# A change to a kernel

A Trainium2 kernel in raw Bass. Each change is traced through the code before it is run; then its result is given, and at the end why.

## The inputs

The reference program's inputs, by name, type and shape:

~~~text
L0_attn_x: float32 [8, 512, 128]
L0_attn_time_maa_x: float32 [1, 1, 128]
L0_attn_time_maa: float32 [4, 1, 1, 128]
L0_attn_time_maa_w1: float32 [128, 128]
L0_attn_time_maa_w2: float32 [4, 128, 32]
L0_attn_time_decay: float32 [1, 1, 128]
L0_attn_time_decay_w1: float32 [64, 128]
L0_attn_time_decay_w2: float32 [128, 64]
L0_attn_time_aaaaa: float32 [1, 1, 128]
L0_attn_time_aaa_w1: float32 [16, 128]
L0_attn_time_aaa_w2: float32 [128, 16]
L0_attn_time_kkk_w1: float32 [16, 128]
L0_attn_time_kkk_w2: float32 [128, 16]
L0_attn_gate_w1: float32 [128, 128]
L0_attn_gate_w2: float32 [128, 128]
L0_attn_time_misc_a: float32 [1, 1, 128]
L0_attn_ma_w1: float32 [16, 128]
L0_attn_ma_w2: float32 [128, 16]
L0_attn_time_misc_k: float32 [1, 1, 128]
L0_attn_mk_w1: float32 [16, 128]
L0_attn_mk_w2: float32 [128, 16]
L0_attn_receptance: float32 [128, 128]
L0_attn_key_w: float32 [128, 128]
L0_attn_value: float32 [128, 128]
L0_attn_output: float32 [128, 128]
L0_attn_ln_w: float32 [128]
L0_attn_ln_b: float32 [128]
L0_attn_time_faaaa: float32 [128]
L0_ffn_Wr: float32 [48, 128]
L0_ffn_W1: float32 [48, 4, 128, 128]
L0_ffn_b1: float32 [48, 4, 128]
L0_ffn_W2: float32 [48, 4, 128, 32]
L0_ffn_b2: float32 [48, 4, 32]
L1_attn_Wq: float32 [256, 128]
L1_attn_Wk: float32 [256, 128]
L1_attn_Wv: float32 [128, 128]
L1_attn_Wo: float32 [128, 128]
L1_ffn_Wg: float32 [128, 8]
L1_ffn_W1: float32 [8, 128, 512]
L1_ffn_b1: float32 [8, 512]
L1_ffn_W2: float32 [8, 512, 128]
L1_ffn_b2: float32 [8, 128]
L2_attn_qkv_w: float32 [128, 384]
L2_attn_qkv_b: float32 [384]
L2_attn_out_w: float32 [128, 128]
L2_attn_out_b: float32 [128]
L2_attn_g_attn: float32 [128]
L2_attn_b_attn: float32 [128]
L2_attn_g1: float32 [128]
L2_attn_b1: float32 [128]
L2_attn_g2: float32 [128]
L2_attn_b2: float32 [128]
L2_attn_w_ctx: float32 [128, 128]
L2_attn_w_x: float32 [128, 128]
L2_attn_b_inl: float32 [128]
L2_attn_ff_w1: float32 [128, 512]
L2_attn_ff_b1: float32 [512]
L2_attn_ff_w2: float32 [512, 128]
L2_attn_ff_b2: float32 [128]
L2_ffn_w1_w: float32 [512, 128]
L2_ffn_w1_s: float32 [512]
L2_ffn_w2_w: float32 [512, 128]
L2_ffn_w2_s: float32 [512]
L2_ffn_h1_w: float32 [512, 512]
L2_ffn_h1_s: float32 [512]
L2_ffn_h2_w: float32 [512, 512]
L2_ffn_h2_s: float32 [512]
L2_ffn_w3_w: float32 [128, 512]
L2_ffn_w3_s: float32 [128]
L3_attn_W_in: float32 [128, 812]
L3_attn_W_out: float32 [256, 128]
L3_attn_dt_bias: float32 [4]
L3_attn_B_bias: float32 [4, 128]
L3_attn_C_bias: float32 [4, 128]
L3_attn_B_norm_w: float32 [128]
L3_attn_C_norm_w: float32 [128]
L3_attn_D: float32 [4]
L3_ffn_Wq: float32 [128, 128]
L3_ffn_Wk: float32 [128, 128]
L3_ffn_Wv: float32 [128, 128]
L3_ffn_Wo: float32 [128, 128]
L3_ffn_Wff: float32 [128, 128]
~~~

## The kernel

This version passes the check below. Parts that the changes do not touch are left out, as marked.

~~~python
from contextlib import ExitStack
import numpy as np
import concourse.bass as bass
from concourse import mybir
F32 = mybir.dt.float32
BF16 = mybir.dt.bfloat16
U32 = mybir.dt.uint32
I32 = mybir.dt.int32
ALU = mybir.AluOpType
ACT = mybir.ActivationFunctionType
AX = mybir.AxisListType
B, T, C = 8, 512, 128
NT = B * T
NB = T // 128
# ... lines 15 to 17 left out
def sems(nc, ctx, tag, names, lanes=1):
    made = {n: [nc.alloc_semaphore(f"{tag}_{n}{a}") for a in range(lanes)] for n in names.split()}
    ctx.callback(clear, nc, [s for lane in made.values() for s in lane])
# ... lines 21 to 29 left out
        ps = ctx.enter_context(nc.psum_tensor(f"n{layer}_ps", [128, 2 * L, T], F32))
# ... lines 31 to 81 left out
def rwkv_pre_phase(nc, K):
    XN, cst, W, Qd = K["XN"], K["cst"], K["w0"], K["Qd"]
    KK, EW, BB, KV, VV, RR, BON, GG = range(8)
    with ExitStack() as ctx:
        S = sems(nc, ctx, "rp", "diff xxx mixps mix delta xf lowps lowr low hips hev kksq z "
                 "lateps a ma mk nrm az ez lz w ew wm km f1 f2 k2 kn rn kkn b vps v k3 rk bonps q stored", LANES)
        ps = ctx.enter_context(nc.psum_tensor("rp_ps", [128, LANES, 4, T], F32))
# ... lines 89 to 177 left out
        def _(pe):
            with pe.Fori(0, IT) as i:
# ... lines 180 to 214 left out
                for a in range(LANES):
                    pe.wait_ge(S["a"][a], i + 1)
                    pe.matmul(ps[:, a, 0, :], W("value"), xf[:, a, 3, :],
# ... lines 218 to 268 left out
def scan_and_experts_phase(nc, K):
# ... lines 270 to 272 left out
    H, N = 16, 8
# ... lines 274 to 279 left out
    with ExitStack() as ctx:
        S = sems(nc, ctx, "rs", "loaded vk steps yprod y stored", LANES)
# ... lines 282 to 296 left out
        before = ctx.enter_context(nc.sbuf_tensor("rs_before", [128, N, N], F32))
        outer = ctx.enter_context(nc.sbuf_tensor("rs_outer", [128, N, N], F32))
        X = sems(nc, ctx, "ex", "w xg idx fetched tps xgt hps h yps y added", EL)
# ... lines 300 to 313 left out
        def load(sp, i, a):
            for q in range(6):
                sp.dma_start(land[:, a, q], Qh[q, :, :, bass.ds((i * LANES + a) * CH, CH)]).then_inc(S["loaded"][a], 16)
# ... lines 317 to 331 left out
        def _(g):
            def pairs(i, a):
                g.wait_ge(S["loaded"][a], 96 * (i + 1))
# ... lines 335 to 341 left out
            def products(i, a, first):
                g.wait_ge(Q["beta"][1 - a], i + a)
                kk, b, b_last = land[:, a, KK], land[:, a, BB], land[:, 1 - a, BB, :, CH - 1:CH]
                if first:
# ... lines 346 to 448 left out
        def _(v):
# ... lines 450 to 454 left out
            with v.Fori(0, IT) as i:
                for a in range(LANES):
                    v.wait_ge(S["vk"][a], i + 1)
                    v.wait_ge(Q["beta"][a], i + 1)
                    v.wait_ge(S["loaded"][a], 96 * (i + 1))
# ... lines 460 to 520 left out
def rwkv_out_phase(nc, K):
# ... lines 522 to 525 left out
    with ExitStack() as ctx:
        S = sems(nc, ctx, "ro", "loaded mean cent sq var std rstd yn ynb yb o sps s", L)
        ps = ctx.enter_context(nc.psum_tensor("ro_ps", [128, L, 2, T], F32))
# ... lines 529 to 532 left out
        def _(sp):
            with sp.Fori(0, IT) as i:
                for a in range(L):
                    sp.wait_ge(S["sps"][a], i)
                    sp.dma_start(y[:, a, 0, :], Yv[i * L + a]).then_inc(S["loaded"][a], 16)
                    sp.dma_start(y[:, a, 1:3, :], Qd[6:8, i * L + a].rearrange("q c t -> c q t")).then_inc(S["loaded"][a], 16)
        @block.tensor
        def _(pe):
            with pe.Fori(0, IT) as i:
                for a in range(L):
                    pe.wait_ge(S["loaded"][a], 32 * (i + 1))
# ... lines 544 to 586 left out
def route_phase(nc, K):
# ... lines 588 to 590 left out
    with ExitStack() as ctx:
# ... lines 592 to 595 left out
        xs = ctx.enter_context(nc.sbuf_tensor("rt_xs", [128, 2, T], F32))
# ... lines 597 to 659 left out
def choice_phase(nc, K):
    cst, IDX, WGT, best, at = K["cst"], K["IDX"], K["WGT"], K["BEST"], K["AT"]
    H = K["LOG"].shape[0]
    half = lambda a: slice(64 * a, 64 * a + E)
    with ExitStack() as ctx:
        P = sems(nc, ctx, "ch", "atf turned side flipped at2 val first diff gated rows neg e rsum w cols idx")
# ... lines 666 to 672 left out
        first = ctx.enter_context(nc.sbuf_tensor("ch_first", [128, E], F32))
# ... lines 674 to 696 left out
        def _(v):
# ... lines 698 to 701 left out
            v.tensor_tensor(first[:], t[:, 0, half(0)], fps[:, 0, :], ALU.is_ge).then_inc(P["first"], 1)
# ... lines 703 to 706 left out
            v.wait_ge(P["first"], 1)
            v.wait_ge(P["diff"], 1)
            v.tensor_tensor(diff[:], diff[:], first[:], ALU.mult).then_inc(P["gated"], 1)
# ... lines 710 to 719 left out
def collect_phase(nc, K):
    GX, cst, Acc = K["GX"], K["cst"], K["Acc"]
    Av = Acc.rearrange("(b j p) c -> b p j c", p=128, j=NB)
    with ExitStack() as ctx:
        S = sems(nc, ctx, "co", "loaded tps g", LANES)
# ... lines 725 to 728 left out
        def _(sp):
            with sp.Fori(0, B // LANES) as i:
                for a in range(LANES):
                    sp.wait_ge(S["tps"][a], i)
                    sp.dma_start(acc[:, a], Av[i * LANES + a]).then_inc(S["loaded"][a], 16)
        @block.tensor
        def _(pe):
            with pe.Fori(0, B // LANES) as i:
                for a in range(LANES):
                    pe.wait_ge(S["loaded"][a], 16 * (i + 1))
# ... lines 739 to 750 left out
def choose_phase(nc, K):
# ... lines 752 to 754 left out
    with ExitStack() as ctx:
        S = sems(nc, ctx, "ch", "logps score", LANES)
# ... lines 757 to 769 left out
        def _(pe):
            with pe.Fori(0, IT) as i:
                for a in range(LANES):
                    pe.wait_ge(S["score"][a], i)
# ... lines 774 to 782 left out
        def _(act):
            with act.Fori(0, IT) as i:
                for a in range(LANES):
                    act.wait_ge(S["logps"][a], i + 1)
                    act.activation(rows[:, bass.ds((i * LANES + a) * T, T)], lps[0:E1, a, :],
                                   ACT.Sigmoid).then_inc(S["score"][a], 1)
        @block.sync
        def _(sp):
            for a in range(LANES):
                sp.wait_ge(S["score"][a], IT)
# ... lines 793 to 835 left out
def ffn1_phase(nc, K):
    XN, GX, W, Gd = K["XN"], K["GX"], K["w1"], K["Gd"]
    F = 4
    with ExitStack() as ctx:
        S = sems(nc, ctx, "f1", "gates used x")
        H = sems(nc, ctx, "f1h", "ps act yps t", E1)
# ... lines 842 to 849 left out
        loaded = sems(nc, ctx, "f1l", "loaded")["loaded"]
        block = ctx.enter_context(nc.Block())
        @block.sync
        def _(sp):
            sp.dma_start(w1[:], K["A"]["f1_w1"].rearrange("e d f -> d e f")).then_inc(loaded, 16)
            sp.dma_start(w2[:], K["A"]["f1_w2"].rearrange("e (f p) c -> p e f c", p=128)).then_inc(loaded, 16)
# ... lines 856 to 861 left out
        def _(pe):
            pe.wait_ge(loaded, 32)
# ... lines 864 to 913 left out
def inertia_phase(nc, K):
# ... lines 915 to 918 left out
    with ExitStack() as ctx:
# ... lines 920 to 922 left out
        R = sems(nc, ctx, "inr", "pre u t v xs", L)
        HF = sems(nc, ctx, "inf", "ps h used", L)
        ps = ctx.enter_context(nc.psum_tensor("in_ps", [128, L, 2, T], F32))
# ... lines 926 to 932 left out
        def _(pe):
            with pe.Fori(0, IT) as i:
# ... lines 935 to 941 left out
                for k in range(ITERS):
                    for a in range(L):
                        if k:
                            pe.wait_ge(R["u"][a], i * ITERS + k)
                            pe.wait_ge(R["v"][a], i * ITERS + k)
                            pe.matmul(ps[:, a, 0, :], step_x[:], vel[:, a, :], start=False,
                                      stop=(k == ITERS - 1), skip_group_check=True).then_inc(R["pre"][a], 1)
# ... lines 949 to 953 left out
                        pe.matmul(ps[:, a, 0, :], W("w_x"), xs[:, a, :], start=False, stop=False,
                                  skip_group_check=True).then_inc(R["pre"][a], 1)
# ... lines 956 to 976 left out
        def _(act):
            with act.Fori(0, IT) as i:
# ... lines 979 to 987 left out
                for k in range(ITERS):
                    for a in range(L):
                        act.wait_ge(R["pre"][a], i * ITERS + k + 1)
                        act.wait_ge(R["v"][a], i * ITERS + k)
                        act.activation(u[:, a, :], ps[:, a, 0, :], ACT.Tanh, bias=W("b_inl")).then_inc(R["u"][a], 1)
# ... lines 993 to 1011 left out
        def _(v):
# ... lines 1013 to 1023 left out
            with v.Fori(0, IT) as i:
# ... lines 1025 to 1031 left out
                for k in range(ITERS):
                    for a in range(L):
                        if k:
                            v.wait_ge(R["xs"][a], i * ITERS + k)
                        else:
                            v.wait_ge(S["n"][a], i + 1)
                        v.scalar_tensor_tensor(out=tmp[:, a, :], in0=vel[:, a, :], scalar=0.9, in1=xs[:, a, :],
                                               op0=ALU.mult, op1=ALU.subtract).then_inc(R["t"][a], 1)
                    for a in range(L):
                        v.wait_ge(R["t"][a], i * ITERS + k + 1)
                        v.wait_ge(R["u"][a], i * ITERS + k + 1)
                        if k:
                            v.wait_ge(R["pre"][a], i * ITERS + k + 1)
                        v.tensor_tensor(vel[:, a, :], tmp[:, a, :], u[:, a, :], ALU.add).then_inc(R["v"][a], 1)
                        v.wait_ge(R["v"][a], i * ITERS + k + 1)
                        v.scalar_tensor_tensor(out=xs[:, a, :], in0=vel[:, a, :], scalar=0.01, in1=xs[:, a, :],
                                               op0=ALU.mult, op1=ALU.add).then_inc(R["xs"][a], 1)
                for a in range(L):
                    v.wait_ge(R["xs"][a], i * ITERS + ITERS)
# ... lines 1051 to 1058 left out
TERMS = ((0, 0), (0, 1), (1, 0), (0, 2), (2, 0), (1, 1))
def split_phase(nc, K, tag, src, wq, wk, wv, tiles, dim, bias=None, qscale=1.0):
    X, VA, Pd = K[src], K["VA"], K["Pd"]
    H = 16
    D = VA.shape[-1] - 1
    N = 2 * tiles
    with ExitStack() as ctx:
        S = sems(nc, ctx, tag, "xs vps v ones")
        U = [sems(nc, ctx, f"{tag}{a}", "ps f hi r1 mid lo stored", N) for a in range(1)][0]
        ps = ctx.enter_context(nc.psum_tensor(tag + "_ps", [128, N, T], F32))
        vps = ctx.enter_context(nc.psum_tensor(tag + "_vps", [128, NB, C], F32))
        xs = ctx.enter_context(nc.sbuf_tensor(tag + "_xs", [128, T], F32))
# ... lines 1071 to 1075 left out
        def _(pe):
            with pe.Fori(0, B) as i:
                for n in range(N):
                    pe.wait_ge(U["f"][n], i)
                    w = (wq if n < tiles else wk)[:, (n % tiles) * 128:(n % tiles + 1) * 128]
                    pe.matmul(ps[:, n, :], w, X[:, bass.ds(i * T, T)], start=True, stop=True).then_inc(U["ps"][n], 1)
# ... lines 1082 to 1087 left out
        def _(act):
            with act.Fori(0, B) as i:
                for n in range(N):
                    act.wait_ge(U["ps"][n], i + 1)
                    act.wait_ge(U["r1"][n], i)
                    act.activation(f[:, n, :], ps[:, n, :], ACT.Identity, scale=qscale if n < tiles else 1.0,
                                   bias=0.0 if bias is None else bias[:, n:n + 1]).then_inc(U["f"][n], 1)
                    act.wait_ge(U["f"][n], i + 1)
                    act.wait_ge(U["stored"][n], 16 * i)
                    act.activation(p[:, n, 0, :], f[:, n, :], ACT.Copy).then_inc(U["hi"][n], 1)
                for n in range(N):
                    act.wait_ge(U["r1"][n], i + 1)
                    act.activation(p[:, n, 1, :], r[:, n, :], ACT.Copy).then_inc(U["mid"][n], 1)
        @block.vector
        def _(v):
            v.memset(VA[:], 1.0).then_inc(S["ones"], 1)
            v.wait_ge(S["ones"], 1)
            with v.Fori(0, B) as i:
                v.wait_ge(S["vps"], i)
                v.tensor_copy(xs[:], X[:, bass.ds(i * T, T)]).then_inc(S["xs"], 1)
                for n in range(N):
                    v.wait_ge(U["hi"][n], i + 1)
                    v.wait_ge(U["lo"][n], i)
                    v.tensor_tensor(r[:, n, :], f[:, n, :], p[:, n, 0, :], ALU.subtract).then_inc(U["r1"][n], 1)
                v.wait_ge(S["vps"], i + 1)
                out = VA[:, bass.ds(i * NB, NB), :, 0:D]
# ... lines 1114 to 1116 left out
                else:
                    v.tensor_tensor(out, got, K["w2"]("v_b_row").rearrange("p (h d) -> p h d", h=H).unsqueeze(
                        1).to_broadcast([128, NB, H, D]), ALU.add).then_inc(S["v"], 1)
                for n in range(N):
                    v.wait_ge(U["mid"][n], i + 1)
                    v.tensor_tensor(p[:, n, 2, :], r[:, n, :], p[:, n, 1, :], ALU.subtract).then_inc(U["lo"][n], 1)
        @block.sync
        def _(sp):
            with sp.Fori(0, B) as i:
                for n in range(N):
                    sp.wait_ge(U["lo"][n], i + 1)
                    sp.dma_start(Pd[i, n // tiles, :, (n % tiles) * 128:(n % tiles + 1) * 128].rearrange("c r t -> r c t"),
                                 p[:, n]).then_inc(U["stored"][n], 16)
            for n in range(N):
                sp.wait_ge(U["stored"][n], 16 * B)
def load_stacks(sp, Pd, row, first, n, qs, ks, loaded, D):
    for at, (pq, pk) in enumerate(TERMS):
        for side, part, dst in ((0, pq, qs), (1, pk, ks)):
            src = Pd[row, side, part, first * D:(first + n) * D]
            sp.dma_start(dst[at * D:(at + 1) * D], src.rearrange("(h d) t -> d h t", d=D)).then_inc(loaded, 16)
GROUPS, GH = 4, 4
def open_bank(pe, K, bank):
    pe.matmul(bank, K["zero"][:, 0:128], K["zero"][:], start=True, stop=False, skip_group_check=True)
def causal_phase(nc, K, tag, dst, D, softmax):
    VA, Pd, cst, out = K["VA"], K["Pd"], K["cst"], K[dst]
    H, DV = GROUPS * GH, 8
    R = len(TERMS) * D + (2 if softmax else 0)
    LOADS = 16 * (2 * len(TERMS) + (1 if softmax else 0))
    SC = (float(1 / np.sqrt(D)),) if softmax else (0.25 * 0.5 ** 0.5,)
    with ExitStack() as ctx:
        S = sems(nc, ctx, tag, "ones den num dsb rec y")
        G = sems(nc, ctx, tag + "g", "loaded out va", GROUPS)
        HD = sems(nc, ctx, tag + "h", "score power masked av", H)
        ps = ctx.enter_context(nc.psum_tensor(tag + "_ps", [128, 2, 3 * T], F32))
        O = ctx.enter_context(nc.psum_tensor(tag + "_o", [128, 2, T], F32))
        qs = ctx.enter_context(nc.sbuf_tensor(tag + "_qs", [R, GROUPS, GH, T], BF16))
        ks = ctx.enter_context(nc.sbuf_tensor(tag + "_ks", [R, GROUPS, GH, T], BF16))
        va = ctx.enter_context(nc.sbuf_tensor(tag + "_va", [128, NB, H, DV + 1], F32))
        vc = ctx.enter_context(nc.sbuf_tensor(tag + "_vc", [128, NB, H, DV], F32))
        pw = ctx.enter_context(nc.sbuf_tensor(tag + "_pw", [128, 2, 3, T], F32))
        osb = ctx.enter_context(nc.sbuf_tensor(tag + "_osb", [128, GROUPS, T], F32))
# ... lines 1158 to 1161 left out
        def _(sp):
            if softmax:
                sp.wait_ge(S["ones"], 1)
            with sp.Fori(0, B) as i:
                for g in range(GROUPS):
                    sp.wait_ge(HD["score"][GH * g + GH - 1], i)
                    load_stacks(sp, Pd, i, g * GH, GH, qs[:, g], ks[:, g], G["loaded"][g], D)
                    if softmax:
                        sp.dma_start(qs[R - 2:R, g], K["Md"][i, :, g * GH:(g + 1) * GH]).then_inc(G["loaded"][g], 16)
        @block.tensor
        def _(pe):
            def scores(i, h):
                g = h // GH
                if h % GH == 0:
                    pe.wait_ge(G["loaded"][g], LOADS * (i + 1))
# ... lines 1177 to 1180 left out
                for jk in range(NB):
                    at, n = KEYS_AT[jk], T - 128 * jk
                    k, q = ks[:, g, h % GH, jk * 128:(jk + 1) * 128], qs[:, g, h % GH, jk * 128:T]
# ... lines 1184 to 1191 left out
                last.then_inc(HD["score"][h], 1)
            def values(i, h):
                g = h // GH
                if h % GH == 0:
                    if g >= 2:
                        pe.wait_ge(G["out"][g - 2], i + 1)
# ... lines 1198 to 1200 left out
                pe.wait_ge(G["va"][g], i + 1)
# ... lines 1202 to 1208 left out
            def turn(i, last):
                for h in range(H):
                    if h + 1 < H:
                        scores(i, h + 1)
                    elif not last:
                        scores(i + 1, 0)
                    values(i, h)
                for g in range(GROUPS):
                    pe.wait_ge(G["out"][g], i + 1)
                if not softmax:
                    pe.matmul(O[:, 0, :], cst("ones")[0:1, :], cst("halfcount"), start=True, stop=False)
                for g in range(GROUPS):
                    last = pe.matmul(O[:, 0, :], cst("close_den")[:, g * 128:(g + 1) * 128], osb[:, g, :],
                                     start=(softmax and g == 0), stop=(g == GROUPS - 1))
                last.then_inc(S["den"], 1)
                for g in range(GROUPS):
                    last = pe.matmul(O[:, 1, :], cst("close")[:, g * 128:(g + 1) * 128], osb[:, g, :],
                                     start=(g == 0), stop=(softmax and g == GROUPS - 1), skip_group_check=True)
                if not softmax:
                    for jk in range(NB):
                        last = pe.matmul(O[:, 1, jk * 128:T], vc[:, jk].rearrange("p h d -> p (h d)"), cst("halfwide")[:, 0:T - 128 * jk],
                                         start=False, stop=(jk == NB - 1), skip_group_check=True)
                last.then_inc(S["num"], 1)
            scores(0, 0)
            with pe.Fori(0, B - 1) as i:
                turn(i, False)
            turn(B - 1, True)
        @block.scalar
        def _(act):
            with act.Fori(0, B) as i:
                for h in range(H):
                    act.wait_ge(HD["score"][h], i + 1)
# ... lines 1241 to 1248 left out
        def _(gp):
            with gp.Fori(0, B) as i:
                for g in range(GROUPS):
# ... lines 1252 to 1257 left out
                    gp.tensor_copy(va[:, :, g * GH:(g + 1) * GH, :],
                                   VA[:, bass.ds(i * NB, NB), g * GH:(g + 1) * GH, :]).then_inc(G["va"][g], 1)
        @block.vector
        def _(v):
            if softmax:
                v.memset(ks[:], 1.0).then_inc(S["ones"], 1)
            with v.Fori(0, B) as i:
                def evacuate(g):
                    v.wait_ge(HD["av"][GH * g + GH - 1], i + 1)
                    v.wait_ge(S["num"], i)
                    v.tensor_copy(osb[:, g, :], O[:, g % 2, :]).then_inc(G["out"][g], 1)
                for h in range(H):
# ... lines 1270 to 1275 left out
                    if h % GH == 1 and h > GH:
                        evacuate(h // GH - 1)
                evacuate(GROUPS - 1)
# ... lines 1279 to 1286 left out
def maxima_and_mlp_phase(nc, K):
# ... lines 1288 to 1290 left out
    Pd, Md, cst, cb = K["Pd"], K["Md"], K["cst"], K["cb"]
    H, D = GROUPS * GH, 8
    R = len(TERMS) * D
    LOADS = 16 * 2 * len(TERMS)
    with ExitStack() as ctx:
        S = sems(nc, ctx, "mx", "tps hi mid stored")
        G = sems(nc, ctx, "mxg", "loaded", GROUPS)["loaded"]
# ... lines 1298 to 1300 left out
        ps = ctx.enter_context(nc.psum_tensor("mx_ps", [128, 3 * T], F32))
# ... lines 1302 to 1306 left out
        qs = ctx.enter_context(nc.sbuf_tensor("mx_qs", [R, GROUPS, GH, T], BF16))
        ks = ctx.enter_context(nc.sbuf_tensor("mx_ks", [R, GROUPS, GH, T], BF16))
# ... lines 1309 to 1312 left out
        def _(sp):
            with sp.Fori(0, B) as i:
                for g in range(GROUPS):
                    sp.wait_ge(HD["far"][GH * g + GH - 1], i)
                    load_stacks(sp, Pd, i, g * GH, GH, qs[:, g], ks[:, g], G[g], D)
        @block.tensor
        def _(pe):
# ... lines 1320 to 1350 left out
            with pe.Fori(0, B) as i:
                for h in range(H):
                    g = h // GH
                    if h % GH == 0:
                        pe.wait_ge(G[g], LOADS * (i + 1))
# ... lines 1356 to 1359 left out
                    for jq in range(NB):
                        at, n = QUERIES_AT[jq], 128 * (jq + 1)
                        q, k = qs[:, g, h % GH, jq * 128:(jq + 1) * 128], ks[:, g, h % GH, :]
                        if jq:
                            pe.matmul(ps[:, at:at + n - 128], q, k[:, 0:n - 128], start=True, stop=True)
                        pe.matmul(ps[:, at + n - 128:at + n], cb("identb"), cb("neg_down"),
                                  start=True, stop=False)
                        last = pe.matmul(ps[:, at + n - 128:at + n], q, k[:, n - 128:n],
                                         start=False, stop=True)
                    last.then_inc(HD["far"][h], 1)
                    layers(i, h)
                layers(i, H)
                pe.wait_ge(HD["top"][H - 1], i + 1)
                pe.wait_ge(S["mid"], i)
                for j in range(NB):
                    last = pe.transpose(tps[:, j * 128:(j + 1) * 128], mx[:, j, :], cst("ident"))
                last.then_inc(S["tps"], 1)
                for step in range(H + 1, STEPS):
                    layers(i, step)
        @block.vector
        def _(v):
            with v.Fori(0, B) as i:
                v.wait_ge(S["tps"], i)
                for h in range(H):
                    v.wait_ge(HD["far"][h], i + 1)
                    for jq in range(NB):
                        at = QUERIES_AT[jq]
                        last = v.tensor_reduce(mx[:, jq, h:h + 1], ps[:, at:at + 128 * (jq + 1)], AX.X,
                                               ALU.max, negate=True)
                    last.then_inc(HD["top"][h], 1)
                    if h < F:
                        f = h
                        v.wait_ge(L[1]["ps"][f], i + 1)
                        v.wait_ge(L[0]["sb"][f], i + 1)
                        v.wait_ge(L[2]["ps"][F - 1], i)
                        v.scalar_tensor_tensor(out=h0[:, f, :], in0=mps[:, 2 * f % F + 1, :], scalar=W("s2")[:, f:f + 1],
                                               in1=h1[:, f, :], op0=ALU.mult, op1=ALU.mult).then_inc(L[1]["sb"][f], 1)
                v.wait_ge(S["tps"], i + 1)
                v.wait_ge(S["stored"], 16 * i)
                v.tensor_copy(parts[:, 0, :], tps[:]).then_inc(S["hi"], 1)
                v.wait_ge(S["hi"], i + 1)
                v.tensor_tensor(parts[:, 1, :], tps[:], parts[:, 0, :], ALU.subtract).then_inc(S["mid"], 1)
                v.wait_ge(M["ops"], i + 1)
                v.tensor_scalar(GX[:, bass.ds(i * T, T)], mps[:, 0, :], W("s3"), None, ALU.mult).then_inc(M["out"], 1)
        @block.scalar
        def _(act):
            with act.Fori(0, B) as i:
                for f in range(F):
                    act.wait_ge(L[0]["ps"][f], i + 1)
                    act.wait_ge(L[3]["ps"][F - 1], i)
                    act.activation(h1[:, f, :], mps[:, 2 * f % F, :], ACT.Silu,
                                   scale=W("s1")[:, f:f + 1]).then_inc(L[0]["sb"][f], 1)
                for n, dst, sc in ((2, h1, "sh1"), (3, h2, "sh2")):
                    for f in range(F):
                        act.wait_ge(L[n]["ps"][f], i + 1)
                        if n == 3:
                            act.wait_ge(M["ops"], i)
                        act.activation(dst[:, f, :], mps[:, f, :], ACT.Gelu,
                                       scale=W(sc)[:, f:f + 1]).then_inc(L[n]["sb"][f], 1)
                act.wait_ge(S["mid"], i + 1)
                act.dma_start(Md[i].rearrange("n h t -> h n t"), parts[:]).then_inc(S["stored"], 16)
            act.wait_ge(S["stored"], 16 * B)
def project_phase(nc, K, tag, name, w, bias=0.0):
    X = K[name]
    L = 4
    with ExitStack() as ctx:
        S = sems(nc, ctx, tag, "ps out", L)
        ps = ctx.enter_context(nc.psum_tensor(tag + "_ps", [128, L, T], F32))
        block = ctx.enter_context(nc.Block())
        @block.tensor
        def _(pe):
            with pe.Fori(0, B // L) as i:
                for a in range(L):
                    pe.wait_ge(S["out"][a], i)
                    pe.matmul(ps[:, a, :], w, X[:, bass.ds((i * L + a) * T, T)],
                              start=True, stop=True).then_inc(S["ps"][a], 1)
        @block.scalar
        def _(act):
            with act.Fori(0, B // L) as i:
                for a in range(L):
                    act.wait_ge(S["ps"][a], i + 1)
                    act.activation(X[:, bass.ds((i * L + a) * T, T)], ps[:, a, :], ACT.Identity,
                                   bias=bias).then_inc(S["out"][a], 1)
def column_attention_phase(nc, K):
# ... lines 1444 to 1452 stand in the diff
        G = sems(nc, ctx, "cag", "loaded out", GROUPS)
        U = sems(nc, ctx, "cau", "score top exp", NB)
        V = sems(nc, ctx, "cav", "value", BUF * NB)
        HD = sems(nc, ctx, "cah", "rz vz", H)
# ... lines 1457 to 1464 stand in the diff
        vs = ctx.enter_context(nc.sbuf_tensor("ca_vs", [128, BUF, NB, D], F32))
        osb = ctx.enter_context(nc.sbuf_tensor("ca_osb", [128, GROUPS, T], F32))
# ... lines 1467 to 1484 stand in the diff
                    if h % GH == 0:
                        if g >= 2:
                            pe.wait_ge(G["out"][g - 2], i + 1)
                        else:
                            pe.wait_ge(G["out"][g + 2], i)
                        open_bank(pe, K, O[:, g % 2, :])
                    pe.wait_ge(HD["vz"][h], i + 1)
                last = h % GH == GH - 1 and jk == NB - 1
                pe.matmul(O[32 * (h % GH):32 * (h % GH) + D, g % 2, :], vs[:, h % BUF, jk, :],
                          pw[:, h % BUF, jk, :], start=False, stop=last, skip_group_check=True
                          ).then_inc(V["value"][h % BUF * NB + jk], 1)
            def close(i):
                for g in range(GROUPS):
                    pe.wait_ge(G["out"][g], i + 1)
                    last = pe.matmul(nps[:], cst("close")[:, g * 128:(g + 1) * 128], osb[:, g, :],
# ... lines 1500 to 1515 stand in the diff
            for h in range(AHEAD):
                for jk in range(NB):
                    score(0, h, jk)
            turn(0, True, False)
            with pe.Fori(1, B - 1) as i:
                turn(i, False, False)
            turn(B - 1, False, True)
            pe.wait_ge(S["y"], B - 1)
            close(B - 1)
        @block.scalar
        def _(act):
            with act.Fori(0, B) as i:
                for h in range(H):
                    for jk in range(NB):
                        act.wait_ge(V["value"][h % BUF * NB + jk], i * (H // BUF) + h // BUF)
                        act.wait_ge(U["top"][jk], i * H + h + 1)
                        act.activation(pw[:, h % BUF, jk, :], ps[:, jk, :], ACT.Exp,
                                       bias=mx[:, h, jk:jk + 1], accum_out=z[:, h, jk:jk + 1]).then_inc(U["exp"][jk], 1)
        @block.vector
        def _(v):
            def weigh(i, h):
                v.wait_ge(U["exp"][NB - 1], i * H + h + 1)
                v.reciprocal(z[:, h, :], z[:, h, :]).then_inc(HD["rz"][h], 1)
                v.wait_ge(HD["rz"][h], i + 1)
                v.wait_ge(V["value"][h % BUF * NB + NB - 1], i * (H // BUF) + h // BUF)
                v.tensor_tensor(vs[:, h % BUF], VA[:, bass.ds(i * NB, NB), h, 0:D],
                                z[:, h, :].unsqueeze(2).to_broadcast([128, NB, D]), ALU.mult).then_inc(HD["vz"][h], 1)
            def evacuate(i, g):
                h = GH * g + GH - 1
                v.wait_ge(V["value"][h % BUF * NB + NB - 1], i * (H // BUF) + h // BUF + 1)
                v.wait_ge(S["num"], i)
                v.tensor_copy(osb[:, g, :], O[:, g % 2, :]).then_inc(G["out"][g], 1)
            def close(i):
                v.wait_ge(S["num"], i + 1)
                v.tensor_copy(GX[:, bass.ds(i * T, T)], nps[:]).then_inc(S["y"], 1)
            def turn(i, first):
                for h in range(H):
                    for jk in range(NB):
                        v.wait_ge(U["score"][jk], i * H + h + 1)
                        v.tensor_reduce(mx[:, h, jk:jk + 1], ps[:, jk, :], AX.X,
                                        ALU.max, negate=True).then_inc(U["top"][jk], 1)
                        if h and jk == 1:
                            weigh(i, h - 1)
                    g = (h - AHEAD - 1) // GH
                    if (h - AHEAD) % GH == 0 and (h > AHEAD or not first):
                        evacuate(i if g >= 0 else i - 1, g % GROUPS)
                    if h == CLOSE + AHEAD + 1 and not first:
                        close(i - 1)
                weigh(i, H - 1)
# ... lines 1565 to 1570 stand in the diff
    GX, cst, W = K["GX"], K["cst"], K["w3"]
    L = 4
    IT = B // L
    with ExitStack() as ctx:
        S = sems(nc, ctx, "lg", "z z1 sq ss std rs n w w1 sq2 ss2 std2 rs2 n2 out", L)
        ps = ctx.enter_context(nc.psum_tensor("lg_ps", [128, L, 2, T], F32))
        z = ctx.enter_context(nc.sbuf_tensor("lg_z", [128, L, T], F32))
        sq = ctx.enter_context(nc.sbuf_tensor("lg_sq", [128, L, T], F32))
        block = ctx.enter_context(nc.Block())
        def row(i, a):
            return bass.ds((i * L + a) * T, T)
        @block.tensor
        def _(pe):
            with pe.Fori(0, IT) as i:
                for a in range(L):
                    pe.wait_ge(S["z1"][a], i)
                    pe.matmul(ps[:, a, 0, :], W("wo"), GX[:, row(i, a)], start=True, stop=True).then_inc(S["z"][a], 1)
                for a in range(L):
                    pe.wait_ge(S["sq"][a], i + 1)
                    pe.wait_ge(S["std"][a], i)
                    pe.matmul(ps[:, a, 1, :], cst("ones"), sq[:, a, :], start=True, stop=True).then_inc(S["ss"][a], 1)
                for a in range(L):
                    pe.wait_ge(S["n"][a], i + 1)
                    pe.wait_ge(S["w1"][a], i)
                    pe.matmul(ps[:, a, 0, :], W("wff"), z[:, a, :], start=True, stop=True).then_inc(S["w"][a], 1)
                for a in range(L):
                    pe.wait_ge(S["sq2"][a], i + 1)
                    pe.wait_ge(S["std2"][a], i)
                    pe.matmul(ps[:, a, 1, :], cst("ones"), sq[:, a, :], start=True, stop=True).then_inc(S["ss2"][a], 1)
        @block.scalar
        def _(act):
            with act.Fori(0, IT) as i:
                for tag, src in (("", "z1"), ("2", "w1")):
                    for a in range(L):
                        act.wait_ge(S[src][a], i + 1)
                        act.activation(sq[:, a, :], z[:, a, :], ACT.Square).then_inc(S["sq" + tag][a], 1)
                    for a in range(L):
                        act.wait_ge(S["ss" + tag][a], i + 1)
                        act.activation(sq[:, a, :], ps[:, a, 1, :], ACT.Ln,
                                       bias=cst("tiny")).then_inc(S["std" + tag][a], 1)
                    for a in range(L):
                        act.wait_ge(S["std" + tag][a], i + 1)
                        act.activation(sq[:, a, :], sq[:, a, :], ACT.Exp, scale=-0.5).then_inc(S["rs" + tag][a], 1)
                for a in range(L):
                    act.wait_ge(S["n2"][a], i + 1)
                    act.activation(GX[:, row(i, a)], z[:, a, :], ACT.Gelu).then_inc(S["out"][a], 1)
        @block.vector
        def _(v):
            with v.Fori(0, IT) as i:
                for tag, src, dst, nd in (("", "z", "z1", "n"), ("2", "w", "w1", "n2")):
                    for a in range(L):
                        v.wait_ge(S[src][a], i + 1)
                        if not tag:
                            v.wait_ge(S["out"][a], i)
                        v.tensor_copy(z[:, a, :], ps[:, a, 0, :]).then_inc(S[dst][a], 1)
                    for a in range(L):
                        v.wait_ge(S["rs" + tag][a], i + 1)
                        v.tensor_tensor(z[:, a, :], z[:, a, :], sq[:, a, :], ALU.mult).then_inc(S[nd][a], 1)
def ssm_rows_phase(nc, K):
    XN, cst, W, Rd, COL = K["XN"], K["cst"], K["w3a"], K["Rd"], K["COL"]
    HB = B * 4
    with ExitStack() as ctx:
        S = sems(nc, ctx, "sr", "ps z az ez lz sp a1 adt ell sub gam bd beta cps col stored sp2")
        ps = ctx.enter_context(nc.psum_tensor("sr_ps", [HB, 3, T], F32))
        cps = ctx.enter_context(nc.psum_tensor("sr_cps", [128, 3, NB, HB], F32))
        z = ctx.enter_context(nc.sbuf_tensor("sr_z", [HB, 2, T], F32))
        e = ctx.enter_context(nc.sbuf_tensor("sr_e", [HB, 2, T], F32))
        q = ctx.enter_context(nc.sbuf_tensor("sr_q", [HB, 6, T], F32))
        block = ctx.enter_context(nc.Block())
        @block.tensor
        def _(pe):
            for n in range(3):
                for b in range(B):
                    last = pe.matmul(ps[:, n, :], W("rows")[:, (n * B + b) * HB:(n * B + b + 1) * HB],
                                     XN[:, b * T:(b + 1) * T], start=(b == 0), stop=(b == B - 1))
            last.then_inc(S["ps"], 1)
            pe.wait_ge(S["ell"], 1)
            pe.wait_ge(S["gam"], 1)
            pe.wait_ge(S["bd"], 1)
            for n in range(3):
# ... lines 1651 to 1694 left out
def ssm_phase(nc, K):
    XN, SX, cst, W, Rd, COL = K["XN"], K["SX"], K["cst"], K["w3a"], K["Rd"], K["COL"]
    H = 4
# ... lines 1698 to 1700 left out
    with ExitStack() as ctx:
# ... lines 1702 to 1704 left out
        ps = ctx.enter_context(nc.psum_tensor("ss_ps", [128, 8, T], F32))
# ... lines 1706 to 1725 left out
        def _(pe):
# ... lines 1727 to 1734 left out
            def turn(i, first):
# ... lines 1736 to 1742 left out
                if not first:
# ... lines 1744 to 1801 left out
            turn(0, True)
            with pe.Fori(1, B) as i:
                turn(i, False)
            out(B - 1)
        @block.scalar
        def _(act):
# ... lines 1808 to 1813 left out
            def turn(i, first):
                act.wait_ge(S["bcps"], i + 1)
                act.wait_ge(S["norm"], i)
                act.activation(sq[:], ps[:, 0:2, :], ACT.Square).then_inc(S["sq"], 1)
                act.wait_ge(S["ang"], i + 1)
                act.wait_ge(S["th"], i)
                act.activation(ang[:], ps[:, 2, :], ACT.Copy).then_inc(S["angsb"], 1)
                if not first:
                    finish(i - 1)
                act.wait_ge(S["ms"], i + 1)
                act.activation(sq[:], ps[:, 5:7, :], ACT.Ln, bias=cst("eps")).then_inc(S["std"], 1)
                act.wait_ge(S["std"], i + 1)
                act.activation(sq[:], sq[:], ACT.Exp, scale=-0.5).then_inc(S["rs"], 1)
                act.wait_ge(S["clamp"], i + 1)
                act.activation(th[:, 2, :], th[:, 0, :], ACT.Sin).then_inc(S["sin"], 1)
                act.activation(th[:, 1, :], th[:, 0, :], ACT.Abs).then_inc(S["abs"], 1)
                act.wait_ge(S["abs"], i + 1)
                act.activation(th[:, 1, :], th[:, 1, :], ACT.Sin, scale=-1.0, bias=cst("halfpi")).then_inc(S["cos"], 1)
                act.wait_ge(S["pj2"], i + 1)
                act.wait_ge(HD["y"][H - 1], i)
                act.activation(xt[:].rearrange("p j f -> p (j f)"), ps[:, 5:7, :].rearrange("p n t -> p (n t)"),
                               ACT.Copy).then_inc(S["xt"], 1)
                def biased(h):
                    if h:
                        act.wait_ge(HD["t2"][h - 1], i + 1)
                    for n in range(2):
                        last = act.activation(tb[:, n, :], bc[:, n, :], ACT.Identity,
                                              bias=W("bc_b")[:, n * H + h:n * H + h + 1])
                    last.then_inc(HD["b0"][h], 1)
                act.wait_ge(S["norm"], i + 1)
                biased(0)
                gate(i, 0)
                gate(i, 1)
                for h in range(H):
                    if h + 1 < H:
                        biased(h + 1)
                    act.wait_ge(HD["dd"][h], i + 1)
                    for g, n in ((0, T), (1, T), (2, 256)):
                        last = act.activation(dec[:, h % 2, g, 0:n], dec[:, h % 2, g, 0:n], ACT.Exp)
                    last.then_inc(HD["dec"][h], 1)
            turn(0, True)
            with act.Fori(1, B) as i:
                turn(i, False)
# ... lines 1857 to 1978 left out
def w0_parts(I):
    L = lambda n: I["L0_attn_" + n]
    return {
# ... lines 1982 to 1985 left out
        "key_w": L("key_w").T, "value": L("value").T, "output": L("output").T,
# ... lines 1987 to 2027 left out
def w3a_parts(I):
# ... lines 2029 to 2038 left out
    return {
# ... lines 2040 to 2046 left out
        "d_row": np.broadcast_to(np.repeat(L("D"), 64), (128, 256)),
# ... lines 2048 to 2055 left out
def closing(first, n):
    out = np.zeros((128, GROUPS, 128), np.float32)
    for g in range(GROUPS):
        for h in range(GH):
            for d in range(8):
                out[32 * h + first + (d if n > 1 else 0), g, 8 * (g * GH + h) + d] = 1
    return out.reshape(128, GROUPS * 128)
# ... lines 2063 to 2106 left out
def update_phase(nc, K, layer, out=None):
    X, SX, GX = K["X"], K["SX"], K["GX"]
    PARTS = 4
    N = NT // PARTS
# ... lines 2111 to 2134 left out
def load_phase(nc, tag, pairs):
    with ExitStack() as ctx:
        loaded = sems(nc, ctx, "ld" + tag, "loaded")["loaded"]
        block = ctx.enter_context(nc.Block())
        @block.sync
        def _(sp):
            for dst, src in pairs:
                sp.dma_start(dst, src).then_inc(loaded, 16)
            sp.wait_ge(loaded, 16 * len(pairs))
# ... lines 2144 to 2153 left out
def network(nc, A, out, places):
    with ExitStack() as ctx:
# ... lines 2156 to 2169 left out
        first = [weights(ctx, "cst"), (K["X"][:], A["x"])]
        with ExitStack() as layer:
            load_phase(nc, "0", first + [weights(layer, "w0")])
# ... lines 2173 to 2193 left out
        with ExitStack() as layer:
# ... lines 2195 to 2197 left out
            K["Pd"] = K["Pd1"]
# ... lines 2199 to 2207 left out
        with ExitStack() as layer:
# ... lines 2209 to 2220 left out
            scratch("Pd", [B, 2, 3, C, T], BF16)
# ... lines 2222 to 2243 left out
def kernel(**inputs):
# ... lines 2245 to 2262 left out
    A = {n: nc.dram_tensor(n, a.shape, _mybir.dt.from_np(a.dtype), kind="ExternalInput").ap()
# ... lines 2264 to 2268 left out
~~~

## The check

Each version is built for the chip and then run in the instruction-level simulator with its race detector on. The run must end, and the outputs must be finite and agree with the reference within bounds. A version can fail by a data race, a semaphore race, a deadlock, NaN or inf, wrong values, a read of memory that it has not written, or a refusal by the build. The simulator fills memory that was never written with NaN and refuses most reads of bytes that still belong to an earlier tile.

## Change 1, to the kernel above

~~~diff
--- before.py
+++ after.py
@@ -1444,9 +1444,9 @@
     GX, VA, Pd, cst = K["GX"], K["VA"], K["Pd"], K["cst"]
     H, D = GROUPS * GH, 8
     R = len(TERMS) * D
-    AHEAD = 3
-    BUF = 4
-    CLOSE = 2
+    AHEAD = 5
+    BUF = 8
+    CLOSE = 4
     LOADS = 16 * 2 * len(TERMS)
     with ExitStack() as ctx:
         S = sems(nc, ctx, "ca", "num y")
@@ -1457,8 +1457,8 @@
         ps = ctx.enter_context(nc.psum_tensor("ca_ps", [128, NB, T], F32))
         O = ctx.enter_context(nc.psum_tensor("ca_o", [128, 2, T], F32))
         nps = ctx.enter_context(nc.psum_tensor("ca_num", [128, T], F32))
-        qs = ctx.enter_context(nc.sbuf_tensor("ca_qs", [R, GROUPS, GH, T], BF16))
-        ks = ctx.enter_context(nc.sbuf_tensor("ca_ks", [R, GROUPS, GH, T], BF16))
+        qs = ctx.enter_context(nc.sbuf_tensor("ca_qs", [R, 2, GH, T], BF16))
+        ks = ctx.enter_context(nc.sbuf_tensor("ca_ks", [R, 2, GH, T], BF16))
         pw = ctx.enter_context(nc.sbuf_tensor("ca_pw", [128, BUF, NB, T], F32))
         mx = ctx.enter_context(nc.sbuf_tensor("ca_mx", [128, H, NB], F32))
         z = ctx.enter_context(nc.sbuf_tensor("ca_z", [128, H, NB], F32))
@@ -1467,18 +1467,22 @@
         block = ctx.enter_context(nc.Block())
         @block.sync
         def _(sp):
-            with sp.Fori(0, B) as i:
+            def turn(i, first):
                 for g in range(GROUPS):
-                    sp.wait_ge(G["out"][g], i)
-                    load_stacks(sp, Pd, i, g * GH, GH, qs[:, g], ks[:, g], G["loaded"][g], D)
+                    if g >= 2 or not first:
+                        sp.wait_ge(U["score"][NB - 1], i * H + GH * (g - 1))
+                    load_stacks(sp, Pd, i, g * GH, GH, qs[:, g % 2], ks[:, g % 2], G["loaded"][g], D)
+            turn(0, True)
+            with sp.Fori(1, B) as i:
+                turn(i, False)
         @block.tensor
         def _(pe):
             def score(i, h, jk):
                 if h % GH == 0 and jk == 0:
                     pe.wait_ge(G["loaded"][h // GH], LOADS * (i + 1))
                 pe.wait_ge(U["exp"][jk], i * H + h)
-                pe.matmul(ps[:, jk, :], ks[:, h // GH, h % GH, jk * 128:(jk + 1) * 128],
-                          qs[:, h // GH, h % GH, :], start=True, stop=True).then_inc(U["score"][jk], 1)
+                pe.matmul(ps[:, jk, :], ks[:, h // GH % 2, h % GH, jk * 128:(jk + 1) * 128],
+                          qs[:, h // GH % 2, h % GH, :], start=True, stop=True).then_inc(U["score"][jk], 1)
             def value(i, h, jk):
                 g = h // GH
                 if jk == 0:
@@ -1500,16 +1504,16 @@
                                      start=(g == 0), stop=(g == GROUPS - 1))
                 last.then_inc(S["num"], 1)
             def turn(i, first, last):
-                for h in range(0, H, 2):
-                    for p in range(2 * NB):
+                for h in range(0, H, GH):
+                    for p in range(GH * NB):
                         ahead, jk = h + AHEAD + p // NB, p % NB
                         if ahead < H:
                             score(i, ahead, jk)
                         elif not last:
                             score(i + 1, ahead - H, jk)
-                        if p % 2:
-                            value(i, h, p // 2)
-                            value(i, h + 1, p // 2)
+                        if p % GH == GH - 1:
+                            for a in range(GH):
+                                value(i, h + a, p // GH)
                     if h == CLOSE and not first:
                         pe.wait_ge(S["y"], i - 1)
                         close(i - 1)
@@ -1565,6 +1569,7 @@
             turn(0, True)
             with v.Fori(1, B) as i:
                 turn(i, False)
+            evacuate(B - 1, GROUPS - 2)
             evacuate(B - 1, GROUPS - 1)
             close(B - 1)
 def l2_gelu_phase(nc, K):
~~~

### Trace

1. The diff, hunk by hunk.
- Constants: `AHEAD` 3→5, `BUF` 4→8, `CLOSE` 2→4. `BUF` sizes `pw`, `vs` and the `V["value"]` semaphores (16→32). `CLOSE` and `AHEAD` also place steps in the unchanged vector `turn`.
- `qs`, `ks`: the group axis shrinks from `GROUPS` (4) to 2.
- Sync: the wait moves from `G["out"][g]` to `U["score"][NB - 1]`; loads go to slot `g % 2`; the first trip is peeled.
- `score`: index `h // GH % 2`.
- PE `turn`: heads step by 4, 16 values of `p`, with four values after every fourth score.
- Vector tail: adds `evacuate(B - 1, GROUPS - 2)`.

2. Space. With T = 512, `pw` goes from 4·4·512·4 = 32 KiB to 64 KiB per partition; `qs` and `ks` each go from 16 KiB to 8 KiB; `vs` goes from 512 B to 1 KiB. Net growth is about 16.5 KiB. The resident tensors are not all printed, so no total can be formed. Semaphores in this phase: 2 + 8 + 12 + 32 + 32 = 86, against the 256 on the core, of which some are reserved; earlier tags register a clear on exit. No refusal shows here.

3. Do the halved stacks get overwritten while still being read? Group 2 goes to slot 0, last read by heads 0..3. For i = 0, g = 2 the wait is `U["score"][3]` ≥ 0 + 4·1 = 4, which is head 3, jk = 3 completed. For g = 3 it is 8, head 7. For i = 1, g = 0 it is 16 − 4 = 12, head 11, the last reader of group 2; g = 1 gives 16, head 15. For g = 0, 1 in the first trip the slots are new. The Trainium skill's PSUM page says matmuls start and complete in program order, so jk = 3 of a head covers jk 0..2. `wait_ge(U["score"][NB - 1], i * H + GH * (g - 1))` closes it.

4. Can loads starve the scores? Head 8 needs group 2 loaded, which needs head 3 scored. Head 3 is in the prologue (`for h in range(AHEAD)`, heads 0..4). Head 4 needs group 1, which the sync queue loads with no wait in trip 0. No cycle here.

5. `pw` and `vs` reuse. ACT writes `pw[:, h % 8, jk]` after `V["value"][h % 8 * 4 + jk]` ≥ 2i + h // 8. For head 8, i = 0, that is 1, the value of head 0. Head 12 needs head 4's. For i = 1, head 0 the bound is 2, reached after heads 0 and 8 of trip 0. `weigh` uses the same count at jk = 3. PE values run jk 0..3 in order for each head, so the counts match.

6. PE order in one turn. Group h = 0 issues scores 5, 6, 7, 8, with values of heads 0..3 at jk = 0, 1, 2, 3 after each. Group h = 4 issues scores 9, 10, 11, 12 and values of heads 4..7. `value(i, 7, 0)` comes after score 9 and needs `vz[7]`, made by `weigh` inside head 8's reductions; score 8 is already issued. That wait can be met.

7. Evacuation places, from `(h - AHEAD) % GH == 0` with AHEAD = 5: h = 1, 5, 9, 13. `g = (h - 6) // 4` is −2, −1, 0, 1. So h = 1 evacuates group 2 of i − 1, h = 5 group 3 of i − 1, h = 9 group 0 of i, h = 13 group 1 of i. In the first turn only h = 9 and 13 fire. The added tail line supplies group 2 of the last row, which no later turn would reach. Every group is evacuated once per row.

8. O bank reuse. `value(i, 0, 0)` waits `G["out"][2]` ≥ i, from the evacuation at vector head 1 of trip i; scores of heads 0..4 of trip i were issued in trip i − 1, so that proceeds. `value(i, 4, 0)` waits `G["out"][3]` ≥ i, from vector head 5. Group 2, `value(i, 8, 0)`, needs group 0's evacuation at vector head 9. Nothing is opened before its evacuation.

9. Now `evacuate` also has `v.wait_ge(S["num"], i)`. Who raises `num`, and when? Only PE `close`, by `last.then_inc(S["num"], 1)`. In trip i it runs `close(i - 1)` under `if h == CLOSE and not first`, placed after the whole `p` loop of group h = 4, hence after scores 9, 10, 11 and 12.

10. Trip 0: the vector at head 9 waits `num` ≥ 0, and passes. PE makes no close. The row finishes its scores, and scores of row 1 heads 0..4 follow.

11. Trip 1. The vector reaches head 9: it needs `U["score"]` ≥ 16 + 10 = 26, which score(1, 9) in PE group 4, p = 0..3, supplies. After head 9's four reductions it calls `evacuate(1, 0)`. The value wait is `V["value"][15]` ≥ 2 + 0 + 1 = 3, head 3 of row 1, met in group 0. The next is `S["num"]` ≥ 1, which only `close(0)` can bring, in PE turn 1 after group 4.

12. Can PE get there? score(1, 10, jk) waits `U["exp"][jk]` ≥ 16 + 10 = 26, head 9's exponent, whose `top` the vector has issued; it passes. At p = 8, score(1, 11, 0) waits `U["exp"][0]` ≥ 16 + 11 = 27. That is head 10's exponent, for which ACT waits `U["top"][0]` ≥ 16 + 10 + 1 = 27. Only the vector's reduction of head 10 makes it, and that lies after `evacuate(1, 0)` in the vector's program.

13. Is there a way out? The cycle is: vector waits `num` = 1 → PE `close(0)` → PE past score(1, 11) → ACT exp of head 10 → vector head 10. Each wait blocks its own in-order instruction stream, and no other printed increment of `num`, `exp` or `top` exists in this phase. For comparison, the old numbers put group 0's evacuation at head 7 and the close after score 6, so score 7 followed the close and no cycle stood.

14. Remaining place: vector `close(i - 1)` is at h = 4 + 5 + 1 = 10, also past the blocked head. The peeled sync block and the tail evacuations add no earlier fault.

15. Weighing: stack slots, `pw` and `vs` reuse and the evacuation list hold. The cycle in trip 1 does not depend on timing. The space sum remains open but no line shows a refusal. The forecast is a deadlock in row 1 of the column attention, the vector waiting on `num` and PE on `exp`.

Verdict before the run: it deadlocks (chance of passing: 3 in 100).

### Result

The version deadlocked.

~~~text
DeadlockException: Deadlock detected!
simulate(): machine quiescent with 32 timeline(s) still parked — deadlock:
  core 0 I-10331: parked on SemWait { wait: SyncWait { sync_type: semaphore, id: 118, ant_name: Some("cau_exp0"), wait_mode: sem_ge_reg, wait_value: None, wait_reg: Some("PE_tmp_10328") }, receive_overhead_ns: 29 }
  core 0 I-10853: parked on SemWait { wait: SyncWait { sync_type: semaphore, id: 114, ant_name: Some("cau_top0"), wait_mode: sem_ge_reg, wait_value: None, wait_reg: Some("Activation_tmp_10850") }, receive_overhead_ns: 8 }
[cut]
~~~

## Trying a fix

Steps 11 to 13 found it. The message shows a PE_tmp wait on `cau_exp0` and an Activation_tmp wait on `cau_top0`: score 11 and head 10's exponent. The rest is cut. PE must close before score 11, and the vector's close must not precede head 7.

~~~diff
--- before.py
+++ after.py
@@ -1447,5 +1447,5 @@
     AHEAD = 5
     BUF = 8
-    CLOSE = 4
+    CLOSE = 0
     LOADS = 16 * 2 * len(TERMS)
     with ExitStack() as ctx:
@@ -1564,5 +1564,5 @@
                     if (h - AHEAD) % GH == 0 and (h > AHEAD or not first):
                         evacuate(i if g >= 0 else i - 1, g % GROUPS)
-                    if h == CLOSE + AHEAD + 1 and not first:
+                    if h == CLOSE + AHEAD + GH - 1 and not first:
                         close(i - 1)
                 weigh(i, H - 1)
~~~

PE now closes after score 8, when `G["out"][3]` needs only vector head 5. The vector closes at 0 + 5 + 4 - 1 = 8, before `evacuate` at head 9 waits on `num`. With the old `+ 1` it would block at head 6 while score 8 needed head 7. The remaining risk is a race that the deadlock hid; the traced reuse waits make it unlikely. Chance of passing: 90 in 100.

The patched version passed the check.

The run confirms the ordering in the simulator and that the unprinted SBUF total fits; the patched version was not run on a chip. The patch cures the fault and keeps the look-ahead of 5, the eight buffers and the two-slot stacks. It gives up only the late close: PE now waits for the previous row's group 3 evacuation before score 9. The second hunk was not run alone, so its need rests on the code.

## Why change 1 failed

The rule comes from the code: each engine's stream is in order, so a wait must not stand ahead of work that its own increment depends on. Before the change the close on PE followed score 6 and the vector's close stood at head 6, ahead of the next group 0 evacuation at head 7. A chip would hang too (not run); the Trainium skill's page on debugging hangs lists unsatisfiable semaphore waits as a cause.

The trace in hindsight. Steps 9 to 13 decided it and hold. The counts recompute: 86 semaphores, 16.5 KiB of growth, evacuations at heads 1, 5, 9 and 13, value count 3, exponent and top counts 27. Step 2's open space sum is settled, since the build reached simulation. The stack slots and buffers of steps 3 to 8 stand unchanged in the patched version, which passed.

To carry over. When a change deepens a look-ahead or regroups an engine's loop, recompute after which score each close now lands, and compare it with the head at which another engine first waits for that close. Where the close has a part on each engine, recompute both places together.
